# A change to a kernel

A Trainium2 kernel in raw Bass. Each change is traced through the code before it is run; then its result is given, and at the end why.

## The inputs

From the reference program:

~~~python
kernel_name = 'mk_recurrent_d2_jaxref_r8_69b37c'
~~~

The reference program's inputs, by name, type and shape:

~~~text
L0_attn_x: float32 [8, 512, 128]
L0_attn_Wq: float32 [128, 128]
L0_attn_bq: float32 [128]
L0_attn_Wk: float32 [128, 128]
L0_attn_bk: float32 [128]
L0_attn_Wv: float32 [128, 128]
L0_attn_bv: float32 [128]
L0_ffn_gate: float32 [128, 8]
L0_ffn_W1: float32 [8, 128, 256]
L0_ffn_b1: float32 [8, 256]
L0_ffn_W2: float32 [8, 256, 128]
L0_ffn_b2: float32 [8, 128]
L1_attn_norm_w: float32 [128]
L1_attn_in_proj_w: float32 [512, 128]
L1_attn_conv_w: float32 [256, 4]
L1_attn_conv_b: float32 [256]
L1_attn_x_proj_w: float32 [40, 256]
L1_attn_dt_proj_w: float32 [256, 8]
L1_attn_dt_proj_b: float32 [256]
L1_attn_A_log: float32 [256, 16]
L1_attn_D: float32 [256]
L1_attn_out_proj_w: float32 [128, 256]
L1_ffn_centroids: float32 [8, 128]
L1_ffn_gamma: float32 [8, 128]
L1_ffn_beta: float32 [8, 128]
L1_ffn_W1: float32 [8, 512, 128]
L1_ffn_b1: float32 [8, 512]
L1_ffn_W2: float32 [8, 128, 512]
L1_ffn_b2: float32 [8, 128]
~~~

## The kernel

This version passes the check below. Parts that the changes do not touch are left out, as marked.

~~~python
from contextlib import ExitStack
import numpy as np
import concourse.bass as bass
from concourse import mybir
F32 = mybir.dt.float32
BF16 = mybir.dt.bfloat16
I32, U32 = mybir.dt.int32, mybir.dt.uint32
ALU = mybir.AluOpType
# ... lines 9 to 15 stand in the diff
NCH = E * H0 // 128
ST = (T - E) // 128 + E
NG = -(-ST // 4)
HC = H1 // 128
DI, NS, TAPS, RANK = 256, 16, 4, 8
NH = DI // 128
STEPS = NS * NH
# ... lines 23 to 29 stand in the diff
        if c < NCH:
            if c % (NCH // E) == 0:
                out.append(("gb", c // (NCH // E)))
            out.append(("h", c))
        if c >= LAG:
            out.append(("m", c - LAG))
# ... lines 36 to 42 stand in the diff
            k = j // 4 + 1
# ... lines 44 to 62 stand in the diff
    + at("A", 0.1953, 0.1993, [("b2", 0)]) + at("A", 0.1980, 0.2480, each("p", NT)) + at("A", 0.2783, 0.2883, [("o", 0)])
    + at("A", 0.2180, 0.8074, chunk_steps())
    + at("A", 0.8551, 0.8591, [("silu", 0)]) + at("A", 0.9351, 0.9451, [("ft", 0)])
    + at("H", 0.0400, 0.0500, [("keep", 0)]) + at("H", 0.3100, 0.3200, [("ln1", 0)])
    + at("H", 0.3700, 0.3904, [("x1T", 0), ("hT", 0)]) + at("H", 0.4304, 0.5204, each("xi", NH) + each("z", NH))
    + at("H", 0.5610, 0.5710, [("sc", 0)]) + at("H", 0.6275, 0.6375, [("bc", 0)]) + at("H", 0.6583, 0.6983, each("dl", NH))
    + at("H", 0.7259, 0.7359, [("rk", 0)]) + at("H", 0.7424, 0.7524, [("ln", 0)]) + at("H", 0.7883, 0.8483, each("du", NH))
# ... lines 70 to 82 stand in the diff
def slots(groups):
    return [[(g, s) for t, g, s in PLACES if g in groups and int(t * STEPS) == k] for k in range(STEPS)]
JOBS = {g: [s for gg, s in ORDER if gg == g and (g, s[0]) not in NO_BANK] for g in "AHFC"}
BANK = {}
# ... lines 87 to 89 left out
IN_BANK = {g: [[s for s in JOBS[g] if BANK[g, s] == k] for k in range(BANKS)] for g in "AHFC"}
LINKS = {("dve", "A"): 32, ("dve", "H"): 48, ("pool", "A"): 2, ("pool", "H"): 8}
class Batch:
    def __init__(self, eng, reg, plus, products=None):
        self.eng, self.reg, self.plus = eng, reg, plus
# ... lines 95 to 97 left out
    def of(self, k, more=0):
        if self.reg is None:
            return self.plus * k + more
        if k not in self.products:
            self.products[k] = self.eng.snap(self.reg * k)
        return self.products[k] + (self.plus * k + more)
# ... lines 104 to 113 left out
def build(nc, ins, out, xs_dram, ys_dram, kept_dram):
    nc.disable_value_cache = True
    ctx = ExitStack()
    with ctx:
        def sb(name, shape, dt=F32):
            return ctx.enter_context(nc.sbuf_tensor(name, shape, dt))
        def sem(name):
            return ctx.enter_context(nc.semaphore(name))
        hs = sb("hs", [128, 2, H1])
        hsT = sb("hsT", [128, 2, H1])
        W = {"b1r": hs[0:96, 0], "b2r": hs[0:96, 1, 0:D], "before": hs[:, 1, D:D + 128]}
        betaM = hsT[:].rearrange("p a b -> p (a b)")[:, 0:E * 96]
# ... lines 126 to 128 left out
        sel = sb("sel", [96, 32, 128], BF16)
# ... lines 130 to 134 left out
        Aneg = sb("Aneg", [128, NH * NS])
        ident = W["ident"]
        b1p = sb("b1p", [96, H1], BF16)
# ... lines 138 to 142 left out
        xr = sb("xr", [128, NT, D])
        ot = sb("ot", [128, NT, D])
# ... lines 145 to 161 left out
        cv, ec = prob[:, 0:NH], prob[:, NH:2 * NH]
# ... lines 163 to 175 left out
        gbs = sb("gbs", [128, 2, T])
        hid = sb("hid", [128, 4, T])
        se, g0T = hid[:, 0], hid[:, 1]
# ... lines 179 to 185 left out
        zg = sb("zg", [128, 2, NH, T])
        bc3 = sb("bc3", [96, 2, T], BF16)
        dt8 = sb("dt8", [128, T])
        delta = sb("delta", [128, 2, NH, T])
        du = sb("du", [128, 2, NH, T])
        am = sb("am", [128, NT])
        alpha = sb("alpha", [128, 2, NT])
# ... lines 193 to 200 left out
        pos = sb("pos", [128, 2, NT], U32)
        upto = sb("upto", [1, ST, E])
        texf = sb("texf", [1, ST])
# ... lines 204 to 222 stand in the diff
        chain = {k: sem("chain_%s_%s" % k) for k in LINKS}
# ... lines 224 to 232 stand in the diff
        def filled(eng, g, step, b):
            eng.wait_ge(ready[g], b.of(len(JOBS[g]), JOBS[g].index(step) + 1))
        def emptied(eng, g, step, b):
            k = BANK[g, step]
            eng.wait_ge(free[g][k], b.of(len(IN_BANK[g][k]), IN_BANK[g][k].index(step) + 1))
        def bank_free(eng, g, step, it, groups):
# ... lines 239 to 242 left out
            at = run.index((g, step))
            if at:
                gg, s = run[at - 1]
                emptied(eng, gg, s, it + AHEAD[gg])
            else:
                before = jobs_of(groups_of(it.plus - 1) if it.reg is None else "AHF")
# ... lines 249 to 273 stand in the diff
            return ap.rearrange("p (i d) -> p i d", i=NT)
        class Link:
            def __init__(self, eng, who, g, b):
                self.eng, self.key, self.b, self.n = eng, (who, g), b, 0
            def __call__(self, ins):
# ... lines 279 to 281 left out
                self.eng.wait_ge(chain[self.key], self.b.of(LINKS[self.key], self.n))
            def end(self):
                if self.n < LINKS[self.key]:
                    self.eng.sem_inc(chain[self.key], LINKS[self.key] - self.n)
        def run(eng, body, after_first=None, before_scan=None):
# ... lines 287 to 306 left out
        def _(sp):
            def load_x(b):
                n = b.of(1)
                if b.reg is not None:
                    n = nc.s_assert_within(n, 3, NB - 1, skip_runtime_bounds_check_because="the loop ends before the last batch")
# ... lines 312 to 318 stand in the diff
                    if g == "F" and g in groups:
                        b = it
                        tiles_k = min(4, ST - 4 * k)
                        if name == "ld":
                            filled(sp, g, ("xs", k - 1), b)
                            sp.dma_start(xs_in[:, 0:tiles_k], xs_dram[4 * k:4 * k + tiles_k].rearrange("i p d -> p i d")
                                         ).then_inc(sig["xs_ld"], 16)
                        elif name == "st":
# ... lines 327 to 334 stand in the diff
                        sp.wait_ge(sig["x1"], b.of(1))
                        sp.sem_inc(sig["sp_go"], 1)
                        load_x(b)
                    elif g == "H" and g in groups and name == "fetch":
                        b = it + 1
                        if "F" in groups:
                            filled(sp, "F", ("xs", NG - 1), it)
                            sp.sem_inc(sig["sp_go"], 1)
                        sp.wait_ge(sig["put"], b.of(16 * NT, 16 * NT))
                        sp.dma_start(xs_in[:], xs_dram[0:4].rearrange("i p d -> p i d")).then_inc(sig["xs_ld"], 16)
                    elif g == "H" and g in groups and name == "keep":
                        b = it + 1
                        since(sp, sig["xr"], b.of(16, -16))
                        sp.sem_inc(sig["sp_go"], 1)
                        sp.wait_ge(sig["x1"], b.of(1, 1))
                        sp.dma_start(kept_dram[1 - par].rearrange("(i p) d -> p i d", p=128), x_tok[:]
                                     ).then_inc(sig["kept"], 16)
                    elif g == "C" and g in groups and name == "xr":
                        b = it + -1
                        since(sp, sig["ot"], b.of(1))
                        sp.sem_inc(sig["sp_go"], 1)
                        sp.wait_ge(sig["kept"], b.of(16, 16))
                        sp.dma_start(xr[:], kept_dram[1 - par].rearrange("(i p) d -> p i d", p=128)
                                     ).then_inc(sig["xr"], 16)
                    elif g == "C" and g in groups and name == "op":
                        b = it + -1
                        sp.wait_ge(sig["ot"], b.of(1, 1))
                        sp.dma_start(out[b.of(1)].rearrange("(i p) d -> p i d", p=128), ot[:]).then_inc(sig["out"], 16)
# ... lines 363 to 373 left out
        def _(pe):
            mm = nc.tensor.matmul
            pe.wait_ge(loads["small"], 16 * len(LOADS["small"]))
            pe.wait_ge(prep_dve, 1)
            def a_step(g, step, it, par, groups):
# ... lines 379 to 472 left out
                if last is not None and (g, name) not in NO_BANK:
                    last.then_inc(ready[g], 1)
            def expert_step(step, b):
# ... lines 476 to 483 left out
                if name == "gb":
                    if i == 0:
                        pe.wait_ge(sig["g_split"], b.of(1, 1))
                    return mm(bank(g, step)[:], sel[:, i], g3[:], start=True, stop=True)
# ... lines 488 to 494 stand in the diff
            expert_of = {}
            def f_step(step, it, par, groups):
# ... lines 497 to 505 left out
                if name == "xs":
                    if i == 0:
                        pe.wait_ge(sig["pos"], b.of(1, 1))
                    pe.wait_ge(sig["xs_ld"], b.of(16 * NG, 16 * (i + 1)))
                    for t in range(min(4, ST - 4 * i)):
                        last = nc.tensor.transpose(w[:, t * 128:(t + 1) * 128], xs_in[:, t], ident[:])
                    last.then_inc(ready[g], 1)
# ... lines 513 to 544 stand in the diff
                pe.wait_ge(sig["yo"], b.of(1, 1))
                for t in range(NT):
# ... lines 547 to 549 left out
                last.then_inc(ready["C"], 1)
# ... lines 551 to 555 left out
                elif step[0] == "op":
                    project(it, groups)
# ... lines 558 to 563 stand in the diff
                    return
                if it.is_(0):
# ... lines 566 to 582 stand in the diff
                pe.wait_ge(prep_dve, 4)
            run(pe, body, beta_products, weights_wait)
        @block.scalar
        def _(act):
            def go(out, in_, func, **k):
                return nc.scalar.activation(out, in_, func, **k)
            def expert_step(step, b):
                g = "A"
                name, i = step
# ... lines 592 to 599 stand in the diff
                    go(hid[:, i % 4], bank(g, step)[:], ACT.Relu, bias=W["b1a"][:, i:i + 1]
                       ).then_inc(free[g][BANK[g, step]], 1)
            def a_step(g, step, b, par):
                name, i = step
                fr = free[g][BANK[g, step]] if (g, name) not in NO_BANK else None
# ... lines 605 to 607 left out
                elif name == "xT":
                    filled(act, g, step, b)
                    since(act, sig["usedA"], b.of(NCH))
                    go(xnT[:], w[:], ACT.Copy).then_inc(fr, 1)
                elif name == "gl":
                    act.wait_ge(sig["g_in"], b.of(1, 1))
                    go(gp[:], gt[:], ACT.Exp).then_inc(sig["g_exp"], 1)
                elif name == "q":
                    filled(act, g, step, b)
                    go(qT, w[:], ACT.Identity, bias=bqs[:], scale=1.0 / D).then_inc(fr, 1)
                elif name == "k":
                    filled(act, g, step, b)
                    go(kT, w[:], ACT.Identity, bias=W["bk"][:]).then_inc(fr, 1)
                elif name == "s":
                    act.wait_ge(sig["smax"], b.of(NT, i + 1))
                    go(prob[:, i], w[:], ACT.Exp, bias=nmax[:, i:i + 1], accum_out=rsum[:, i:i + 1]).then_inc(fr, 1)
                elif name == "p":
                    filled(act, g, step, b)
                    go(probT[:, i], w[:], ACT.Copy).then_inc(fr, 1)
# ... lines 627 to 642 left out
                elif name == "z":
                    filled(act, g, step, b)
                    go(zr[:, i], w[:], ACT.Copy, scale=0.5)
                    go(ez[:, i], w[:], ACT.Tanh, scale=0.5).then_inc(fr, 1)
                    act.wait_ge(sig["cv"], b.of(NH, i + 1))
                    go(ec[:, i], cv[:, i], ACT.Tanh).then_inc(sig["ec"], 1)
                elif name == "bc":
                    filled(act, g, step, b)
                    go(dt8[96:96 + RANK], w[96:96 + RANK], ACT.Copy)
                    go(bc3[:, par], w[0:96], ACT.Copy).then_inc(sig["bc_hi"], 1)
                elif name == "sc":
                    act.wait_ge(sig["hot"], b.of(1, 1))
                    go(alpha[:, par], am[:], ACT.Exp, scale=-1.0).then_inc(sig["a_exp"], 1)
                elif name == "dl":
                    filled(act, g, step, b)
                    go(rl[:, i], w[:], ACT.Relu, bias=W["dtb"][:, i:i + 1])
                    go(ab[:, i], w[:], ACT.Abs, bias=W["dtb"][:, i:i + 1]).then_inc(fr, 1)
                    emptied(act, g, step, b)
                    go(ab[:, i], ab[:, i], ACT.Exp, scale=-1.0).then_inc(sig["e_out"], 1)
                elif name == "ln":
                    for h in range(NH):
                        act.wait_ge(sig["e_out"], b.of(NH, h + 1))
                        go(cv[:, h], ab[:, h], ACT.Ln, bias=1.0).then_inc(sig["sp"], 1)
            def f_step(step, b, par):
                g = "F"
                name, i = step
                if (g, name) not in NO_BANK:
# ... lines 670 to 712 stand in the diff
                    a_step(g, step, it + AHEAD[g], 1 - par)
                elif g == "F":
                    f_step(step, it, par)
# ... lines 716 to 733 stand in the diff
                            do(g, step, it, par)
            def decay_rates():
                act.wait_ge(loads["mamba"], 16 * len(LOADS["mamba"]))
                go(Aneg[:], W["alog"][:], ACT.Exp).then_inc(prep_act, 1)
# ... lines 738 to 743 left out
        def _(dve):
# ... lines 745 to 773 left out
            def a_step(g, step, b, par, with_a):
                name, i = step
                fr = free[g][BANK[g, step]] if (g, name) not in NO_BANK else None
# ... lines 777 to 793 left out
                elif name == "gl":
# ... lines 795 to 799 left out
                    dve.sem_inc(fr, 1)
# ... lines 801 to 819 left out
                elif name == "o":
                    filled(dve, g, step, b)
                    since(dve, sig["out"], b.of(16, -32))
# ... lines 823 to 830 stand in the diff
                elif name == "ft":
                    filled(dve, g, step, b)
                    V.scalar_tensor_tensor(tmp, tiles(w[:]), 0.5, s_tok, ALU.mult, ALU.mult).then_inc(fr, 1)
                    emptied(dve, g, step, b)
                    since(dve, sig["kept"], b.of(16))
                    V.tensor_tensor(x_tok[:], x_in[:], tmp, ALU.add).then_inc(sig["x1"], 1)
                elif name == "ln1":
                    if with_a:
                        filled(dve, "A", ("o", 0), b + 1)
                    dve.wait_ge(sig["x1"], b.of(1, 1))
                    moments(g, x_tok, "mean1")
                    dve.wait_ge(sig["rstd1"], b.of(1, 1))
# ... lines 843 to 845 left out
                    last.then_inc(sig["xn1"], 1)
                    dve.wait_ge(sig["xn1"], b.of(1, 1))
                    for t in range(NT):
                        last = V.tensor_scalar(ht_tok[:, t], xn1_tok[:, par, t], rstd2[:, t:t + 1], None, ALU.mult)
                    last.then_inc(sig["ht"], 1)
# ... lines 851 to 881 left out
                elif name == "rk":
# ... lines 883 to 898 left out
                    V.tensor_copy(pos[:, par], posf[:]).then_inc(sig["pos"], 1)
                elif name == "dl":
                    dve.wait_ge(sig["e_out"], b.of(NH, i + 1))
                    lk[g](V.tensor_scalar(ez[:, i], ab[:, i], 1.0, -1.0, ALU.add, ALU.add))
                    lk[g](V.scalar_tensor_tensor(ez[:, i], ez[:, i], -1.0, ab[:, i], ALU.mult, ALU.add))
                    V.tensor_tensor(rl[:, i], rl[:, i], ez[:, i], ALU.add).then_inc(sig["e_kept"], 1)
                elif name == "du" and i == 0:
                    finish_delta(dve, V, lk[g], i, b, par)
            def f_step(step, b, par):
                g = "F"
                name, i = step
                if name == "ft":
                    dve.wait_ge(sig["got"], b.of(16 * NT, 16 * NT))
                    dve.wait_ge(sig["alpha"], b.of(1, 1))
                    for t in range(NT):
                        last = V.scalar_tensor_tensor(fe[:, t], fe[:, t], alpha[:, par, t:t + 1],
                                                      xn1_tok[:, par, t], ALU.mult, ALU.add)
                    last.then_inc(sig["r1"], 1)
                    dve.wait_ge(sig["r1"], b.of(1, 1))
# ... lines 918 to 943 stand in the diff
                    V.tensor_tensor(ot[:], tiles(bank("C", step)[:]), xn1_tok[:, par], ALU.add
                                    ).then_inc(free["C"][BANK["C", step]], 1)
                    emptied(dve, "C", step, b)
                    dve.wait_ge(sig["g1"], b.of(1, 1))
                    V.scalar_tensor_tensor(ot[:], ot[:], 0.5, g1[:], ALU.mult, ALU.mult).then_inc(sig["s1"], 1)
# ... lines 949 to 955 left out
            def body(it, par, groups):
# ... lines 957 to 972 stand in the diff
                            do(g, step, it, par, groups)
# ... lines 974 to 976 left out
            def prepare():
                def own(ins):
                    own.n += 1
                    ins.then_inc(prep_own, 1)
                    dve.wait_ge(prep_own, own.n)
                own.n = 0
                def split(raw, parts, n):
# ... lines 984 to 986 left out
                    own(V.tensor_copy(midp[64:96, 0:n], raw[64:96]))
                    own(V.tensor_tensor(parts[64:96], raw[64:96], midp[64:96, 0:n], ALU.subtract))
                dve.wait_ge(prep_pe, 1)
# ... lines 990 to 996 stand in the diff
                dve.wait_ge(prep_act, 1)
# ... lines 998 to 1003 stand in the diff
                dve.wait_ge(loads["ffn1"], 16 * len(LOADS["ffn1"]))
                V.memset(betaM, 0.0).then_inc(prep_memset, 1)
# ... lines 1006 to 1020 left out
            V.tensor_copy(before_b[:], W["before"])
            V.tensor_scalar(mask_b[:], ident[:], -(2.0 ** 126), None, ALU.mult).then_inc(prep_dve, 1)
            run(dve, body, after_first, prepare)
        @block.gpsimd
        def _(pool):
            G = nc.gpsimd
            lk = {}
            def a_step(g, step, b, par):
                name, i = step
                if name in ("ln0", "ln1"):
# ... lines 1031 to 1036 left out
                    else:
                        lk[g](last)
                        lk[g](G.tensor_tensor(q2[:], rstd[:], rstd[:], ALU.mult))
# ... lines 1040 to 1047 stand in the diff
                        if b.is_(0):
                            pool.wait_ge(sig["xs_zero"], 16 * NG)
                        since(pool, sig["xs_ld"], b.of(16 * NG))
                        pool.sem_inc(sig["go"], 1)
                    G.indirect_dma_start(xs_dram.rearrange("i p d -> (i p) d"),
                                         bass.IndirectOffsetOnAxis(pos[:, par, i:i + 1], 0),
                                         xn1_tok[:, par, i], None).then_inc(sig["put"], 16)
                elif name == "du" and i == 1:
                    finish_delta(pool, G, lk[g], i, b, par)
            def f_step(step, b, par):
                g = "F"
                name, i = step
                if name == "get":
                    if i == 0:
                        pool.wait_ge(sig["ys_out"], b.of(16 * NG, 16 * NG))
                        since(pool, sig["g1"], b.of(1))
                        pool.sem_inc(sig["go"], 1)
                    G.indirect_dma_start(fe[:, i], None, ys_dram.rearrange("i p d -> (i p) d"),
                                         bass.IndirectOffsetOnAxis(pos[:, par, i:i + 1], 0)).then_inc(sig["got"], 16)
# ... lines 1067 to 1075 stand in the diff
                elif g == "F":
                    f_step(step, it, par)
                elif step[0] == "op":
                    b = it + -1
                    pool.wait_ge(sig["s1"], b.of(1, 1))
                    pool.wait_ge(sig["xr"], b.of(16, 16))
                    G.tensor_tensor(ot[:], ot[:], xr[:], ALU.add).then_inc(sig["ot"], 1)
            def body(it, par, groups):
                for g in "AH":
                    lk[g] = Link(pool, "pool", g, it + AHEAD[g])
# ... lines 1086 to 1096 stand in the diff
                            do(g, step, it, par)
                for g in "AH":
# ... lines 1099 to 1101 left out
def layouts(i):
# ... lines 1103 to 1108 left out
    bc3 = np.concatenate([bcrows] * 3 + [xp[:RANK]], 0).T
# ... lines 1110 to 1134 left out
def kernel(**inputs):
# ... lines 1136 to 1145 left out
    xs_dram, ys_dram = (nc.dram_tensor(n, (ST, 128, D), F32, kind="Internal").ap() for n in ("xs_dram", "ys_dram"))
# ... lines 1147 to 1150 left out
~~~

## The check

Each version is built for the chip and then run in the instruction-level simulator with its race detector on. The run must end, and the outputs must be finite and agree with the reference within bounds. A version can fail by a data race, a semaphore race, a deadlock, NaN or inf, wrong values, a read of memory that it has not written, or a refusal by the build. The simulator fills memory that was never written with NaN and refuses most reads of bytes that still belong to an earlier tile. The race detector takes semaphore waits and drains, with what follows from them, as order. Queue order serves between TensorE's matmuls and transposes, except in the row-tile case below; on another engine it does not order a compute instruction's write after an earlier compute instruction's read, whatever the distance. It also counts as data races, when nothing orders them, two engines on one PSUM bank and 32-partition quadrant, reads included; two matmuls from different row tiles of one tiling mode into one bank and quadrant; and two Pool instructions in which different Q7 cores both read or both write the same 16 partitions, the cores being counted from each operand's start partition. A wait on an engine's compute instruction covers its earlier compute instructions. Most reads of SBUF or PSUM bytes last written under another tensor's name are refused, padding included.

## Change 1, to the kernel above

~~~diff
--- before.py
+++ after.py
@@ -9,7 +9,6 @@
 ACT = mybir.ActivationFunctionType
 AX = mybir.AxisListType
 NB, T, D = 8, 512, 128
-SUM_LAG = 2
 NT = T // 128
 E = 8
 H0, H1 = 256, 512
@@ -23,7 +22,10 @@
 EPS = 1e-5
 PAIRED = 1 + (NB - 3) // 2 * 2
 LAG = 3
-BANKS = 4
+BANKS = 3
+ROT = 2
+DECAYS = 4
+STATES = 4
 def chunk_steps():
     out = []
     for c in range(NCH + LAG):
@@ -36,7 +38,7 @@
     return out
 def tile_steps():
     out = [("xs", 0), ("ld", 1)]
-    for j in range(ST + 2):
+    for j in range(ST + 1):
         if j < ST:
             out.append(("h", j))
         if j % 4 == 1 and j // 4 + 1 < NG:
@@ -44,19 +46,19 @@
             out.append(("xs", k))
             if k + 1 < NG:
                 out.append(("ld", k + 1))
-        if 1 <= j <= ST:
-            out.append(("t", j - 1))
-        if j >= 2:
-            out.append(("y", j - 2))
-            if (j - 2) % 4 == 3 or j - 2 == ST - 1:
-                out += [("ye", (j - 2) // 4), ("st", (j - 2) // 4)]
+        if j >= 1:
+            out.append(("y", j - 1))
+            if (j - 1) % 4 == 3 or j == ST:
+                out.append(("st", (j - 1) // 4))
     return out
+def group_tiles(k):
+    return range(4 * k, min(4 * k + 4, ST))
 def at(group, start, end, steps):
     return [(start + (end - start) * k / len(steps), group, s) for k, s in enumerate(steps)]
 def each(name, n):
     return [(name, i) for i in range(n)]
 PLACES = (
-    at("C", 0.0000, 0.0040, [("xr", 0)]) + at("C", 0.0000, 0.0040, [("y", 0)]) + at("C", 0.0459, 0.0499, [("op", 0)])
+    at("C", 0.0000, 0.0040, [("xr", 0)]) + at("C", 0.0350, 0.0390, [("y", 0)]) + at("C", 0.0700, 0.0740, [("op", 0)])
     + at("A", 0.0000, 0.0100, [("xin", 0)]) + at("A", 0.0300, 0.0400, [("ln0", 0)]) + at("A", 0.0600, 0.0700, [("xT", 0)])
     + at("A", 0.0700, 0.1100, [("gl", 0), ("q", 0), ("k", 0), ("v", 0)])
     + at("A", 0.0889, 0.1016, [("gate", 0)]) + at("A", 0.1147, 0.1894, each("s", NT)) + at("A", 0.1530, 0.1580, [("gT", 0)])
@@ -70,13 +72,14 @@
     + at("H", 0.7583, 0.8183, each("put", NT))
     + at("H", 0.8983, 0.9083, [("fetch", 0)])
     + at("F", 0.0150, 0.8000, tile_steps())
+    + [(max(0.0, (NH * n - 1.5) / STEPS), "F", ("c", n)) for n in range(NS)]
     + at("F", 0.8600, 0.9142, each("get", NT)) + at("F", 0.9676, 0.9716, [("ft", 0)]) + at("F", 0.9850, 0.9890, [("silu", 0)]))
 PLACES.sort(key=lambda x: x[0])
 ORDER = [(g, s) for _, g, s in PLACES]
 assert ORDER.index(("A", ("gT", 0))) < ORDER.index(("A", ("s", NT - 1)))
 NO_BANK = {("A", k) for k in ("xin", "ln0", "gate", "b2", "m", "silu")} | {
     ("H", k) for k in ("keep", "fetch", "ln1", "ln", "du", "put")} | {("C", "xr"), ("C", "y")} | {
-    ("F", k) for k in ("ld", "y", "ye", "st", "get", "ft", "silu")}
+    ("F", k) for k in ("ld", "st", "get", "ft", "silu")}
 AHEAD = {"A": 2, "H": 1, "F": 0, "C": -1}
 def groups_of(it):
     return "".join(g for g in "AHFC" if 0 <= it + AHEAD[g] < NB)
@@ -204,19 +207,17 @@
         texp = sb("texp", [1, 2, ST], I32)
         xs_in = sb("xs_in", [128, 4, D])
         xsT = sb("xsT", [128, 2, T])
-        ys = sb("ys", [128, 4, D])
+        ys = sb("ys", [128, 8, D])
         fe = sb("fe", [128, NT, D])
-        g1 = ys
-        dA = sb("dA", [128, 2, T])
-        st = sb("st", [128, 4, T])
-        Bs = sb("Bs", [128, 2, T])
+        g1 = ys[:, 0:4]
+        diagD = sb("diagD", [128, NH, 128])
+        dA = sb("dA", [128, DECAYS, T])
+        st = sb("st", [128, STATES, T])
         Cs = sb("Cs", [128, 2, T])
-        y = sb("y", [128, NH, T])
         work = [ctx.enter_context(nc.psum_tensor(f"work{k}", [128, T], F32)) for k in range(BANKS)]
         facc = ctx.enter_context(nc.psum_tensor("facc", [128, T], F32))
-        yps = ctx.enter_context(nc.psum_tensor("yps", [128, T], F32))
-        Bps = ctx.enter_context(nc.psum_tensor("Bps", [128, T], F32))
-        Cps = ctx.enter_context(nc.psum_tensor("Cps", [128, T], F32))
+        rot = [ctx.enter_context(nc.psum_tensor(f"rot{k}", [128, T], F32)) for k in range(ROT)]
+        yacc = ctx.enter_context(nc.psum_tensor("yacc", [128, NH, T], F32))
         loads = {k: sem("load_" + k) for k in ("small", "ffn0", "mamba", "ffn1")}
         ready = {g: sem("ready" + g) for g in "AHFC"}
         free = {g: [sem(f"free{g}{k}") for k in range(BANKS)] for g in "AHFC"}
@@ -224,9 +225,9 @@
         prep_act, prep_pe, prep_dve, prep_own, prep_memset = (sem("prep_" + k) for k in ("act", "pe", "dve", "own", "memset"))
         sig = {n: sem(n) for n in (
             "x_in", "stats", "mean0", "rstd0", "xn0", "smax", "g_in", "g_exp", "g_rep", "g_hi", "g_split", "hot",
-            "siluA_e", "g0T", "x1", "mean1", "rstd1", "xn1", "ht", "cv", "pos", "put", "go", "sp_go", "kept", "xr", "xs_ld", "xs_zero", "ye", "ys_out", "got", "ec", "u", "zg", "bc_hi", "bc3",
-            "e_out", "sp", "e_kept", "du0", "du1", "gated_dve", "gated_pool", "usedA", "usedF", "a_exp", "alpha", "r1", "siluF_e",
-            "g1", "B_in", "C_in", "B_out", "C_out", "dA", "dBu0", "dBu1", "scan", "P", "y_sum", "yo", "s1", "ot", "out")}
+            "siluA_e", "g0T", "x1", "mean1", "rstd1", "xn1", "ht", "cv", "pos", "put", "go", "sp_go", "kept", "xr", "xs_ld", "xs_zero", "ys_out", "got", "ec", "u", "zg", "bc_hi", "bc3",
+            "e_out", "sp", "e_kept", "du0", "du1", "gated", "usedA", "a_exp", "alpha", "r1", "siluF_e",
+            "g1", "B_in", "dA", "dBu", "scan", "P", "y_sum", "yo", "s1", "ot", "out")}
         def since(eng, semaphore, value):
             if not isinstance(value, int) or value > 0:
                 eng.wait_ge(semaphore, value)
@@ -249,25 +250,11 @@
                 if before:
                     gg, s = before[-1]
                     emptied(eng, gg, s, it + (AHEAD[gg] - 1))
-        gated = (sig["gated_dve"], sig["gated_pool"])
-        def gate_hidden(eng, vector, i, b):
-            emptied(eng, "A", ("h", i), b)
-            emptied(eng, "A", ("gb", i // (NCH // E)), b)
-            vector.tensor_tensor(hid[:, i % 4], hid[:, i % 4], gbs[:, i // (NCH // E) % 2], ALU.mult
-                                 ).then_inc(gated[i % 2], 1)
         def finish_delta(eng, vector, link, h, b, par):
             eng.wait_ge(sig["e_kept"], b.of(NH, h + 1))
             eng.wait_ge(sig["sp"], b.of(NH, h + 1))
             link(vector.tensor_tensor(delta[:, par, h], rl[:, h], cv[:, h], ALU.add))
             vector.tensor_tensor(du[:, par, h], delta[:, par, h], u[:, par, h], ALU.mult).then_inc(sig["du%d" % h], 1)
-        dBu = (sig["dBu0"], sig["dBu1"])
-        def scan_input(eng, vector, s, b, par):
-            n, h = divmod(s, NH)
-            if n == 0:
-                eng.wait_ge(sig["du%d" % h], b.of(1, 1))
-            eng.wait_ge(sig["B_out"], b.of(NS, n + 1))
-            since(eng, sig["y_sum"], b.of(STEPS, s - 3))
-            vector.tensor_tensor(st[:, s % 4], Bs[:, n % 2], du[:, par, h], ALU.mult).then_inc(dBu[h], 1)
         def bank(g, step):
             return work[BANK[g, step]]
         def tiles(ap):
@@ -312,7 +299,7 @@
                 sp.dma_start(x_in[:], ins["x"][0][n].rearrange("(i p) d -> p i d", p=128)
                              ).then_inc(sig["x_in"], 16)
             def body(it, par, groups):
-                for k in (NG, 16, 16 * NG, 16 * NT, len(JOBS["F"])):
+                for k in {1, 16, 16 * NG, 16 * NT, len(JOBS["F"])} | {len(x) for x in IN_BANK["F"]}:
                     it.of(k)
                 for g, step in ORDER:
                     name, k = step
@@ -327,8 +314,10 @@
                             if k == 0:
                                 since(sp, sig["got"], b.of(16 * NT))
                                 sp.sem_inc(sig["sp_go"], 1)
-                            sp.wait_ge(sig["ye"], b.of(NG, k + 1))
-                            sp.dma_start(ys_dram[4 * k:4 * k + tiles_k].rearrange("i p d -> p i d"), ys[:, 0:tiles_k]
+                            for i in group_tiles(k):
+                                emptied(sp, g, ("y", i), b)
+                            c = 4 * (k % 2)
+                            sp.dma_start(ys_dram[4 * k:4 * k + tiles_k].rearrange("i p d -> p i d"), ys[:, c:c + tiles_k]
                                          ).then_inc(sig["ys_out"], 16)
                     elif g == "A" and g in groups and name == "xin" and not it.is_(-2):
                         b = it + 2
@@ -488,7 +477,7 @@
                 if name == "h":
                     return mm(bank(g, step)[:], W["w1a"][:, i * 128:(i + 1) * 128], xnT[:], start=True, stop=True)
                 if name == "m":
-                    pe.wait_ge(gated[i % 2], b.of(NCH // 2, i // 2 + 1))
+                    pe.wait_ge(sig["gated"], b.of(NCH, i + 1))
                     return mm(facc[:], W["w2a"][:, i * 128:(i + 1) * 128], hid[:, i % 4],
                               start=False, stop=(i == NCH - 1)).then_inc(sig["usedA"], 1)
             f_par = [0]
@@ -513,32 +502,38 @@
                 elif name == "h":
                     if i % 4 == 0:
                         emptied(pe, g, ("xs", i // 4), b)
-                    mm(w[:], sel[:, bass.ds(e, 1)].rearrange("p a b -> p (a b)"), b1p[:], start=True, stop=False)
-                    mm(w[:], xsT[:, i // 4 % 2, i % 4 * 128:(i % 4 + 1) * 128], W["w1f"][:, bass.ds(e * H1, H1)],
-                       start=False, stop=True).then_inc(ready[g], 1)
-                elif name == "t":
-                    emptied(pe, g, ("h", i), b)
+                    of_e = sel[:, bass.ds(e, 1)].rearrange("p a b -> p (a b)")
                     for c in range(HC):
-                        last = nc.tensor.transpose(w[:, c * 128:(c + 1) * 128], hs[:, i % 2, c * 128:(c + 1) * 128], ident[:])
+                        r = w[:, c * 128:(c + 1) * 128]
+                        mm(r, b1p[:, c * 128:(c + 1) * 128], of_e, start=True, stop=False)
+                        last = mm(r, W["w1f"][:, bass.ds(e * H1 + c * 128, 128)],
+                                  xsT[:, i // 4 % 2, i % 4 * 128:(i % 4 + 1) * 128], start=False, stop=True)
                     last.then_inc(ready[g], 1)
                 elif name == "y":
-                    emptied(pe, g, ("t", i), b)
-                    if i % 4 == 0:
-                        since(pe, sig["ye"], b.of(NG, i // 4))
+                    emptied(pe, g, ("h", i), b)
                     e = expert_of[i]
-                    r = yps[:, i % 4 * 128:(i % 4 + 1) * 128]
+                    r = w[:, 0:D]
                     mm(r, sel[:, bass.ds(e, 1)].rearrange("p a b -> p (a b)"), b2p[:], start=True, stop=False)
                     for c in range(HC):
                         last = mm(r, hsT[:, i % 2, c * 128:(c + 1) * 128], W["w2f"][:, bass.ds(e * H1 + c * 128, 128)],
                                   start=False, stop=(c == HC - 1))
-                    last.then_inc(sig["usedF"], 1)
-            def spread(n, b, par):
+                    last.then_inc(ready[g], 1)
+                elif name == "c":
+                    if i == 0:
+                        pe.wait_ge(sig["bc3"], b.of(1, 1))
+                    mm(w[:], sel[:, NS + i], bc3[:, par], start=True, stop=True).then_inc(ready[g], 1)
+            def spread(s, b, par):
+                if s == 0:
+                    pe.wait_ge(sig["bc3"], b.of(1, 1))
+                since(pe, sig["scan"], b.of(STEPS, s - ROT + 1))
+                mm(rot[s % ROT][:], sel[:, s // NH], bc3[:, par], start=True, stop=True).then_inc(sig["B_in"], 1)
+            def add_state(s, b, par):
+                n, h = divmod(s, NH)
                 if n == 0:
-                    pe.wait_ge(sig["bc3"], b.of(1, 1))
-                since(pe, sig["B_out"], b.of(NS, n))
-                mm(Bps[:], sel[:, n], bc3[:, par], start=True, stop=True).then_inc(sig["B_in"], 1)
-                since(pe, sig["C_out"], b.of(NS, n))
-                mm(Cps[:], sel[:, NS + n], bc3[:, par], start=True, stop=True).then_inc(sig["C_in"], 1)
+                    since(pe, sig["yo"], b.of(1))
+                    mm(yacc[:, h], diagD[:, h], u[:, par, h], start=True, stop=False)
+                pe.wait_ge(sig["P"], b.of(STEPS, s + 1))
+                mm(yacc[:, h], ident[:], st[:, s % STATES], start=False, stop=(n == NS - 1)).then_inc(sig["y_sum"], 1)
             def project(it, groups):
                 b, par = it + -1, 1 - f_par[0]
                 bank_free(pe, "C", ("op", 0), it, groups)
@@ -558,6 +553,9 @@
             def body(it, par, groups):
                 f_par[0] = par
                 if "F" not in groups:
+                    if "C" in groups:
+                        for s in range(STEPS - 2, STEPS):
+                            add_state(s, it + -1, 1 - par)
                     for g, step in ORDER:
                         if g in groups:
                             do(g, step, it, par, groups)
@@ -566,17 +564,21 @@
                     spread(0, it, par)
                 deal = slots(groups)
                 for s in range(STEPS):
+                    if s + 1 < STEPS:
+                        spread(s + 1, it, par)
+                    if s >= 2:
+                        add_state(s - 2, it, par)
+                    elif "C" in groups:
+                        add_state(STEPS - 2 + s, it + -1, 1 - par)
                     for g, step in deal[s]:
                         do(g, step, it, par, groups)
-                    if s % NH == 0 and s // NH + 1 < NS:
-                        spread(s // NH + 1, it, par)
-                    elif s == STEPS - NH and "H" in groups:
-                        spread(0, it + 1, 1 - par)
+                if "H" in groups:
+                    spread(0, it + 1, 1 - par)
             def beta_products():
                 pe.wait_ge(loads["ffn1"], 16 * len(LOADS["ffn1"]))
                 pe.wait_ge(prep_dve, 3)
                 for e in range(E):
-                    last = mm(yps[0:96], betaM[:, e * 96:(e + 1) * 96], W["w1f"][:, e * H1:(e + 1) * H1],
+                    last = mm(yacc[0:96, 0], betaM[:, e * 96:(e + 1) * 96], W["w1f"][:, e * H1:(e + 1) * H1],
                               start=(e == 0), stop=(e == E - 1))
                 last.then_inc(prep_pe, 1)
             def weights_wait():
@@ -592,8 +594,7 @@
                 per = NCH // E
                 filled(act, g, step, b)
                 if name == "gb":
-                    for s in gated:
-                        since(act, s, b.of(NCH // 2, (i - 1) * per // 2 if i >= 2 else 0))
+                    since(act, sig["gated"], b.of(NCH, (i - 1) * per if i >= 2 else 0))
                     go(gbs[:, i % 2], bank(g, step)[:], ACT.Copy).then_inc(free[g][BANK[g, step]], 1)
                 else:
                     since(act, sig["usedA"], b.of(NCH, i - 3 if i >= 4 else 0))
@@ -670,43 +671,28 @@
                     filled(act, g, step, b)
                     w, fr = bank(g, step), free[g][BANK[g, step]]
                 if name == "xs":
-                    if i == 0:
-                        since(act, ready[g], b.of(len(JOBS[g])))
-                    elif i >= 2:
-                        filled(act, g, ("h", 4 * i - 5), b)
                     n = min(4, ST - 4 * i) * 128
                     go(xsT[:, i % 2, 0:n], w[:, 0:n], ACT.Copy).then_inc(fr, 1)
                 elif name == "h":
-                    if i >= 2:
-                        filled(act, g, ("t", i - 2), b)
-                    go(hs[:, i % 2], w[:], ACT.Relu).then_inc(fr, 1)
-                elif name == "t":
-                    since(act, sig["usedF"], b.of(ST, i - 1 if i >= 2 else 0))
-                    go(hsT[:, i % 2], w[:], ACT.Copy).then_inc(fr, 1)
-                elif name == "ye":
-                    act.wait_ge(sig["usedF"], b.of(ST, min(4 * i + 4, ST)))
-                    since(act, sig["ys_out"], b.of(16 * NG, 16 * i))
+                    go(hsT[:, i % 2], w[:], ACT.Relu).then_inc(fr, 1)
+                elif name == "y":
+                    if i % 4 == 0:
+                        since(act, sig["ys_out"], b.of(16 * NG, 16 * (i // 4 - 1) if i >= 8 else 0))
                     if i == 0:
                         since(act, sig["s1"], b.of(1))
-                    n = min(4, ST - 4 * i)
-                    go(ys[:, 0:n], tiles(yps[:])[:, 0:n], ACT.Copy).then_inc(sig["ye"], 1)
+                    go(ys[:, i % 8], w[:, 0:D], ACT.Copy).then_inc(fr, 1)
+                elif name == "c":
+                    since(act, sig["P"], b.of(STEPS, NH * (i - 1)))
+                    go(Cs[:, i % 2], w[:], ACT.Copy).then_inc(fr, 1)
                 elif name == "silu":
                     act.wait_ge(sig["r1"], b.of(1, 1))
                     go(g1[:], fe[:], ACT.Tanh, scale=0.5).then_inc(sig["siluF_e"], 1)
-            def copy_bc(n, b):
-                act.wait_ge(sig["B_in"], b.of(NS, n + 1))
-                for h in range(NH):
-                    since(act, dBu[h], b.of(NS, n - 1))
-                go(Bs[:, n % 2], Bps[:], ACT.Copy).then_inc(sig["B_out"], 1)
-                act.wait_ge(sig["C_in"], b.of(NS, n + 1))
-                since(act, sig["P"], b.of(STEPS, NH * (n - 1)))
-                go(Cs[:, n % 2], Cps[:], ACT.Copy).then_inc(sig["C_out"], 1)
             def decay(s, b, par):
                 n, h = divmod(s, NH)
                 if n == 0:
                     act.wait_ge(sig["du%d" % h], b.of(1, 1))
-                since(act, sig["scan"], b.of(STEPS, s - 1))
-                go(dA[:, s % 2], delta[:, par, h], ACT.Exp, scale=Aneg[:, h * NS + n:h * NS + n + 1]
+                since(act, sig["scan"], b.of(STEPS, s - DECAYS + 1))
+                go(dA[:, s % DECAYS], delta[:, par, h], ACT.Exp, scale=Aneg[:, h * NS + n:h * NS + n + 1]
                    ).then_inc(sig["dA"], 1)
             def do(g, step, it, par):
                 if g in "AH":
@@ -716,18 +702,16 @@
             def body(it, par, groups):
                 if "F" in groups:
                     if it.is_(0):
-                        copy_bc(0, it)
-                    decay(0, it, par)
+                        decay(0, it, par)
+                        decay(1, it, par)
                     deal = slots(groups)
                     for s in range(STEPS):
-                        if s + 1 < STEPS:
-                            decay(s + 1, it, par)
+                        if s + 2 < STEPS:
+                            decay(s + 2, it, par)
+                        elif "H" in groups:
+                            decay(s + 2 - STEPS, it + 1, 1 - par)
                         for g, step in deal[s]:
                             do(g, step, it, par)
-                        if s % NH == 0 and s // NH + 1 < NS:
-                            copy_bc(s // NH + 1, it)
-                        elif s == STEPS - NH and "H" in groups:
-                            copy_bc(0, it + 1)
                 else:
                     for g, step in ORDER:
                         if g in groups:
@@ -823,8 +807,6 @@
                     lk[g](V.reciprocal(rs[:], rsum[:]))
                     V.tensor_tensor(s_tok, tiles(w[:]), rs[:].unsqueeze(2).broadcast_to([128, NT, D]), ALU.mult
                                     ).then_inc(fr, 1)
-                elif name == "h" and i % 2 == 0:
-                    gate_hidden(dve, V, i, b)
                 elif name == "silu":
                     dve.wait_ge(sig["siluA_e"], b.of(1, 1))
                     V.scalar_tensor_tensor(g0T, se, 1.0, facc[:], ALU.add, ALU.mult).then_inc(sig["g0T"], 1)
@@ -918,26 +900,22 @@
                 elif name == "silu":
                     dve.wait_ge(sig["siluF_e"], b.of(1, 1))
                     V.scalar_tensor_tensor(g1[:], g1[:], 1.0, fe[:], ALU.add, ALU.mult).then_inc(sig["g1"], 1)
+            def scan_input(s, b, par):
+                n, h = divmod(s, NH)
+                if n == 0:
+                    dve.wait_ge(sig["du%d" % h], b.of(1, 1))
+                dve.wait_ge(sig["B_in"], b.of(STEPS, s + 1))
+                V.tensor_tensor(rot[s % ROT][:], rot[s % ROT][:], du[:, par, h], ALU.mult).then_inc(sig["dBu"], 1)
             def scan(s, b):
                 dve.wait_ge(sig["dA"], b.of(STEPS, s + 1))
-                dve.wait_ge(dBu[s % NH], b.of(NS, s // NH + 1))
-                V.tensor_tensor_scan(st[:, s % 4], dA[:, s % 2], st[:, s % 4], 0.0, ALU.mult, ALU.add
+                dve.wait_ge(sig["dBu"], b.of(STEPS, s + 1))
+                since(dve, sig["y_sum"], b.of(STEPS, s - STATES + 1))
+                V.tensor_tensor_scan(st[:, s % STATES], dA[:, s % DECAYS], rot[s % ROT][:], 0.0, ALU.mult, ALU.add
                                      ).then_inc(sig["scan"], 1)
-            def add_state(s, b, par):
-                n, h = divmod(s, NH)
-                dve.wait_ge(sig["P"], b.of(STEPS, s + 1))
-                if n == 0:
-                    V.scalar_tensor_tensor(y[:, h], u[:, par, h], W["dskip"][:, h:h + 1], st[:, s % 4],
-                                           ALU.mult, ALU.add).then_inc(sig["y_sum"], 1)
-                else:
-                    dve.wait_ge(sig["y_sum"], b.of(STEPS, s - 1))
-                    V.tensor_tensor(y[:, h], y[:, h], st[:, s % 4], ALU.add).then_inc(sig["y_sum"], 1)
             def c_step(step, b, par):
                 if step[0] == "y":
-                    for s in range(STEPS - SUM_LAG, STEPS):
-                        add_state(s, b, par)
                     dve.wait_ge(sig["y_sum"], b.of(STEPS, STEPS))
-                    V.tensor_tensor(du[:, par], y[:], zg[:, par], ALU.mult).then_inc(sig["yo"], 1)
+                    V.tensor_tensor(du[:, par], yacc[:], zg[:, par], ALU.mult).then_inc(sig["yo"], 1)
                 elif step[0] == "op":
                     filled(dve, "C", step, b)
                     since(dve, sig["out"], b.of(16))
@@ -957,16 +935,12 @@
                 for g in "AH":
                     lk[g] = Link(dve, "dve", g, it + AHEAD[g])
                 if "F" in groups:
-                    scan_input(dve, V, 0, it, par)
                     deal = slots(groups)
                     for s in range(STEPS):
-                        scan(s, it)
-                        if s >= SUM_LAG:
-                            add_state(s - SUM_LAG, it, par)
+                        scan_input(s, it, par)
                         for g, step in deal[s]:
                             do(g, step, it, par, groups)
-                        if s % NH == 1 and s + 1 < STEPS:
-                            scan_input(dve, V, s + 1, it, par)
+                        scan(s, it)
                 else:
                     for g, step in ORDER:
                         if g in groups:
@@ -990,7 +964,7 @@
                 for e in range(E):
                     V.tensor_scalar(W["w1f"][:, e * H1:(e + 1) * H1], W["w1f"][:, e * H1:(e + 1) * H1],
                                     W["gammaT"][:, e:e + 1], None, ALU.mult)
-                own(V.tensor_tensor(W["b1r"], yps[0:96], W["b1r"], ALU.add))
+                own(V.tensor_tensor(W["b1r"], yacc[0:96, 0], W["b1r"], ALU.add))
                 split(W["b1r"], b1p, H1)
                 split(W["b2r"], b2p, D)
                 dve.sem_inc(prep_dve, 1)
@@ -998,6 +972,8 @@
                 V.tensor_scalar(Aneg[:], Aneg[:], -1.0, None, ALU.mult).then_inc(prep_dve, 1)
             def after_first():
                 dve.wait_ge(loads["mamba"], 16 * len(LOADS["mamba"]))
+                for h in range(NH):
+                    V.tensor_scalar(diagD[:, h], ident[:], W["dskip"][:, h:h + 1], None, ALU.mult)
                 V.tensor_scalar(W["conv_w"][:], W["conv_w"][:], 0.5, None, ALU.mult)
                 V.tensor_scalar(W["conv_b"][:], W["conv_b"][:], 0.5, None, ALU.mult)
                 V.tensor_scalar(W["winT"][:], W["winT"][:], W["norm_w"][:], None, ALU.mult).then_inc(prep_dve, 1)
@@ -1040,8 +1016,11 @@
                         lk[g](G.tensor_tensor(q2[:], q2[:], mv[:, :, 1], ALU.mult))
                         lk[g](G.tensor_tensor(q2[:], q2[:], eps[:], ALU.add))
                         G.tensor_tensor(rstd2[:], q2[:], neghalf[:], ALU.pow).then_inc(sig["rstd1"], 1)
-                elif name == "h" and i % 2 == 1:
-                    gate_hidden(pool, G, i, b)
+                elif name == "h":
+                    emptied(pool, "A", ("h", i), b)
+                    emptied(pool, "A", ("gb", i // (NCH // E)), b)
+                    G.tensor_tensor(hid[:, i % 4], hid[:, i % 4], gbs[:, i // (NCH // E) % 2], ALU.mult
+                                    ).then_inc(sig["gated"], 1)
                 elif name == "put":
                     if i == 0:
                         pool.wait_ge(sig["pos"], b.of(1, 1))
@@ -1067,9 +1046,9 @@
             def times_c(s, b):
                 n, h = divmod(s, NH)
                 if h == 0:
-                    pool.wait_ge(sig["C_out"], b.of(NS, n + 1))
+                    emptied(pool, "F", ("c", n), b)
                 pool.wait_ge(sig["scan"], b.of(STEPS, s + 1))
-                G.tensor_tensor(st[:, s % 4], st[:, s % 4], Cs[:, n % 2], ALU.mult).then_inc(sig["P"], 1)
+                G.tensor_tensor(st[:, s % STATES], st[:, s % STATES], Cs[:, n % 2], ALU.mult).then_inc(sig["P"], 1)
             def do(g, step, it, par):
                 if g in "AH":
                     a_step(g, step, it + AHEAD[g], 1 - par)
@@ -1086,11 +1065,11 @@
                 if "F" in groups:
                     deal = slots(groups)
                     for s in range(STEPS):
-                        if s % NH == 0:
-                            scan_input(pool, G, s + 1, it, par)
-                        times_c(s, it)
+                        if s:
+                            times_c(s - 1, it)
                         for g, step in deal[s]:
                             do(g, step, it, par)
+                    times_c(STEPS - 1, it)
                 else:
                     for g, step in ORDER:
                         if g in groups:
~~~

### Trace

1. Hunks in order.
 - SUM_LAG goes; BANKS is 3, ROT 2, DECAYS 4, STATES 4.
 - tile_steps loses "t" and "ye"; "y" follows "h" by one tile.
 - PLACES: C "y" and "op" move later; 16 "c" steps join F. NO_BANK: F "y" and "c" now take banks.
 - Buffers: ys has 8 tiles, g1 = ys[:, 0:4]; diagD is new, dA has 4 slots; Bs and y are gone. PSUM: rot0, rot1, yacc replace yps, Bps, Cps.
 - Semaphores: one "gated", one "dBu"; "ye", "usedF", "C_in", "B_out", "C_out" go.
 - SP "st" waits on the "y" evacuations and picks half of ys.
 - PE: "h" yields transposed hidden tiles; "y", "c", spread and add_state are new or recast.
 - ACT: "h", "y", "c", decay two steps ahead. DVE: scan_input in PSUM, y read from yacc, diagD. Pool: all gating, times_c one step late.

2. Space. PSUM: 3 work + facc + 2 rot + yacc (2 x 512 fp32, two banks) = 8 banks of 2 KiB, exactly full. SBUF per partition: dA +4096, ys +2048, diagD +1024, Bs -4096, y -4096, so 1024 bytes less. Both fit.

3. Shapes of "h". `mm(r, b1p[:, c*128:...], of_e)` gives [128 hidden, 128 tokens] with the bias of expert e in every column; the w1f product adds to it. Four groups share a bank, but each is complete before the next start clears the bits, and clearing leaves data. hsT[:, i % 2] gets the layout that the transposes gave. "y" reads and writes w[:, 0:D] only, and all of it is written.

4. Removed waits in ACT "h". Does Relu of tile i overwrite hsT[i % 2] while PE still reads it for y i-2? PE order is h0, h1, y0, h2, y1, h3; h2 is after y0, and matmuls complete in order. `filled(act, g, step, b)` for h2 therefore covers y0. xsT is alike: xs 2 comes after h5, while group 0 ended at h3. betaM in hsT was read by PE before any "h".

5. rot. spread(s) waits scan >= 32b + s - 1, so scan(s-2), the last reader of that slot, is done. DVE waits B_in >= 32b + s + 1, multiplies in place (one PSUM input, fp32 output), and scan waits dBu. Trips: s=0 in batch 1 waits scan >= 31, which is scan(30); s=2 waits 1 of the batch; s=31 waits 30. No collision in these banks.

6. yacc and st. add_state(0) waits yo >= b, then starts bank 0 with diagD; s=1 starts bank 1. DVE "y" waits y_sum >= 32(b+1). The diagD product precedes the P wait: who orders diagD? It is written before winT's prep_dve increment, and `pe.wait_ge(prep_dve, 4)` precedes the scan. That wait also follows the DVE read of yacc[0:96, 0] for b1r. u was finished before bc3 of that batch, on which spread waits. scan(s) waits y_sum >= 32b + s - 3, so add_state(s-4) freed st[s % 4].

7. Does the new pipeline deadlock? PE at step s needs scan(s-1) and P from times_c(s-2), both issued at step s-1. DVE scan(s) needs add_state(s-4), PE step s-2, and decay(s), ACT step s-2. The carry-over add_states at steps 0 and 1 feed "y" at DVE step 1 (0.0350 x 32 = 1.12), and add_state(0) at PE step 2 waits on that. Every wait points back. decay for the next batch at steps 30, 31 needs du0, du1, placed in steps 25 and 26. The assignment lines of BANK are left out; evacuators printed here need only earlier ORDER items.

8. Cs. "c" n sits in step 2n-2 (n=1: 0; n=15: 28). ACT waits P >= 32b + 2(n-1), so times_c(2n-3) is done, the last user of that half. times_c(2n) is at Pool step 2n+1 and waits `emptied(pool, "F", ("c", n), b)`. First trip n=0 waits 32b - 2, which covers n=14. Closed.

9. Gating on Pool alone. m i waits gated >= 16b + i + 1; gb i waits (i-1)*2 chunks, gbs[i % 2]'s last user; ACT h i waits usedA i-3. Each count has one incrementing engine, so they hold.

10. ys. ST = 504//128 + 8 = 11, NG = 3. st0 reads ys[0:4], st1 ys[4:8], st2 ys[0:3]. ACT y 8 writes ys[:, 0], which st0 reads. Its guard is `16 * (i // 4 - 1) if i >= 8 else 0`: ys_out >= 48b + 16. Question: can only st0 bring the count there?
 SP's "st" waits for k=1 are `emptied(sp, g, ("y", i), b)` for i = 4..7 and nothing on ys_out. ACT y 4 waits only ys_out >= 48b, true already. So st1 may be issued while st0 is in flight. F order is y3, st0, h5, xs2, y4, ..., y7, st1, h9, y8: st1 needs y7, y8 follows y7, and nothing puts y8 before st1. Both DMAs increment the same semaphore by 16.

11. Could the SP queue order st0's completion before st1's? The Trainium skill's DMA page says completion is not FIFO per issuing engine, and that with two DMAs in flight on one semaphore a wait can pass on the later one's increments. So 48b + 16 can be met by a mix of the two, with st0 still reading ys[0:4].
 The removed code had one store in flight: "ye" i waited ys_out >= 16i before the copy that st i needed. xs_ld still has that form: ld k waits filled xs k-1.
 Does another SP step between st0 and st1 wait for ys_out? The printed SP steps (ld, xin, fetch, keep, xr, op) wait on other semaphores. Pool "get" waits the full 48(b+1), unambiguous but later.

12. Other places. y0's wait 48b is a full count, and s1 protects g1's half. ACT silu writes g1 after r1, which follows got and so all stores. The SP product set holds every multiplier that its new waits use.

13. Weighing. Arithmetic, space, PSUM banks and the step pipeline close. One fault remains: ACT's wait for 16 of ys_out with st0 and st1 both possibly outstanding. It exists from batch 0 (y 8 waits 16) and does not depend on values. In the simulated timing st0 probably finishes long before, so values would stay right; the detector should object to a wait that different increments can meet. The matching overwrite of ys[:, 0] against st0 is the same fault as a data race, ranked second. The doubt is whether stores of one queue count as ordered.

Verdict before the run: it fails with a semaphore race (chance of passing: 27 in 100).

### Result

The version was refused by the build.

~~~text
AssertionError: a register-held lhsT / LDWEIGHTS address is not supported with float32 operands
  line 276, in run: body(const + it, it % 2, groups_of(it))
  line 574, in body: do(g, step, it, par, groups)
  line 550, in do: f_step(step, it, par, groups)
  line 509, in f_step: last = mm(r, W["w1f"][:, bass.ds(e * H1 + c * 128, 128)],
~~~

## Trying a fix

The message refuses a register-held float32 stationary address; its line 509 is the second product of "h". The change swapped the operands there: `W["w1f"][:, bass.ds(e * H1 + c * 128, 128)]`, addressed by the expert register, became lhsT. The bias product is allowed: b1p is static and `of_e` moves; "y" keeps w2f moving and its register-held sel is BF16. The repair here has w1f moving, which yields tokens by hidden, so "t" transposes it. Restoring only "h" and "t" needs no expert register on another engine. All F banks, the "c" steps and the eight-tile ys stay. The patch also closes step 10's fault, which the refusal hid: SP now waits for 16k of ys_out before store k, so st1 cannot meet y 8's wait for st0.

~~~diff
--- before.py
+++ after.py
@@ -39,5 +39,5 @@
 def tile_steps():
     out = [("xs", 0), ("ld", 1)]
-    for j in range(ST + 1):
+    for j in range(ST + 2):
         if j < ST:
             out.append(("h", j))
@@ -47,8 +47,10 @@
             if k + 1 < NG:
                 out.append(("ld", k + 1))
-        if j >= 1:
-            out.append(("y", j - 1))
-            if (j - 1) % 4 == 3 or j == ST:
-                out.append(("st", (j - 1) // 4))
+        if 1 <= j <= ST:
+            out.append(("t", j - 1))
+        if j >= 2:
+            out.append(("y", j - 2))
+            if (j - 2) % 4 == 3 or j - 2 == ST - 1:
+                out.append(("st", (j - 2) // 4))
     return out
 def group_tiles(k):
@@ -317,4 +319,5 @@
                             for i in group_tiles(k):
                                 emptied(sp, g, ("y", i), b)
+                            since(sp, sig["ys_out"], b.of(16 * NG, 16 * k))
                             c = 4 * (k % 2)
                             sp.dma_start(ys_dram[4 * k:4 * k + tiles_k].rearrange("i p d -> p i d"), ys[:, c:c + tiles_k]
@@ -503,13 +506,14 @@
                     if i % 4 == 0:
                         emptied(pe, g, ("xs", i // 4), b)
-                    of_e = sel[:, bass.ds(e, 1)].rearrange("p a b -> p (a b)")
+                    mm(w[:], sel[:, bass.ds(e, 1)].rearrange("p a b -> p (a b)"), b1p[:], start=True, stop=False)
+                    mm(w[:], xsT[:, i // 4 % 2, i % 4 * 128:(i % 4 + 1) * 128], W["w1f"][:, bass.ds(e * H1, H1)],
+                       start=False, stop=True).then_inc(ready[g], 1)
+                elif name == "t":
+                    emptied(pe, g, ("h", i), b)
                     for c in range(HC):
-                        r = w[:, c * 128:(c + 1) * 128]
-                        mm(r, b1p[:, c * 128:(c + 1) * 128], of_e, start=True, stop=False)
-                        last = mm(r, W["w1f"][:, bass.ds(e * H1 + c * 128, 128)],
-                                  xsT[:, i // 4 % 2, i % 4 * 128:(i % 4 + 1) * 128], start=False, stop=True)
+                        last = nc.tensor.transpose(w[:, c * 128:(c + 1) * 128], hs[:, i % 2, c * 128:(c + 1) * 128], ident[:])
                     last.then_inc(ready[g], 1)
                 elif name == "y":
-                    emptied(pe, g, ("h", i), b)
+                    emptied(pe, g, ("t", i), b)
                     e = expert_of[i]
                     r = w[:, 0:D]
@@ -675,5 +679,7 @@
                     go(xsT[:, i % 2, 0:n], w[:, 0:n], ACT.Copy).then_inc(fr, 1)
                 elif name == "h":
-                    go(hsT[:, i % 2], w[:], ACT.Relu).then_inc(fr, 1)
+                    go(hs[:, i % 2], w[:], ACT.Relu).then_inc(fr, 1)
+                elif name == "t":
+                    go(hsT[:, i % 2], w[:], ACT.Copy).then_inc(fr, 1)
                 elif name == "y":
                     if i % 4 == 0:
~~~

The float32 weights move again, so the refusal should go. TensorE order puts t i-2 before h i and y i-2 before t i, so ACT's fill waits guard both halves of hs and hsT. No memory is added. F banks now serve 52 jobs, and the bank assignment, likely generic, is left out. Each store follows its predecessor's completion, so 16 of ys_out can only mean st0. Registers for multipliers and a hidden race remain the main risks. Chance of passing: 66 in 100.

The patched version passed the check.

The run confirms that the refusal is gone and that the two parts pass together; the patched version was not run on a chip. The patch cures the refusal. It gives up the transposed "h" product and the one-tile distance from "h" to "y", and the SP wait gives up the overlap of consecutive stores. No run tested that wait alone, so a race in `ys_out` rests on the code. The generic bank assignment was a guess at left-out lines.

## Why change 1 failed

The build's own message states the deciding rule, and it turns on the operand's place, its dtype and how its address is held. The starting kernel kept within it in "h": `xsT` at static offsets was lhsT, a register-held slice of `w1f` moved, and the only register-held lhsT was `sel`, declared `BF16`.

For `ys_out`, an increment that a wait did not count is safe only when ordered after the wait or after the counted increments.

On a chip. The build refuses this version, so no program exists and nothing reaches a chip.

The trace in hindsight. Step 3 went wrong. It checked the output layout, shapes and accumulation groups of "h", and never asked whether the swapped operands were legal. It quoted `mm(r, b1p[:, c*128:...], of_e)` and passed over the next product as "the w1f product adds to it", although the printed diff showed the register-held slice of `w1f` leaving the rhs place for the lhsT place.

Step 13's "One fault remains" is therefore false. Its doubt was confined to queue order, and the verdict named a semaphore race where the build refused the version.

The refusal came before any simulation, so no run tested the suspicion of steps 10 and 11. It stands by the code: the increment of st1 was ordered neither after the wait of y 8 nor after the increments of st0. In the patched version SP issues st1 only after `ys_out` has reached 48b + 16, and st1's increments follow those of st0.

To carry over. When a change swaps the operands of a matmul, check the new lhsT for a `bass.ds` with a register index and look up its dtype: this build refuses a register-held lhsT address with float32 operands, while the patched version uses a register-held slice of the same `w1f` as the moving operand and passes.
